# A change to a kernel

A Trainium2 kernel in raw Bass. Each change is traced through the code before it is run; then its result is given, and at the end why.

## The inputs

The reference program's inputs, by name, type and shape:

~~~text
L0_attn_x: float32 [4, 2048, 256]
L0_attn_wq: float32 [256, 256]
L0_attn_bq: float32 [256]
L0_attn_wk: float32 [256, 256]
L0_attn_bk: float32 [256]
L0_attn_wv: float32 [256, 256]
L0_attn_bv: float32 [256]
L0_attn_wo: float32 [256, 256]
L0_attn_bo: float32 [256]
L0_ffn_Wg: float32 [8, 256, 256]
L0_ffn_Wu: float32 [8, 256, 256]
L0_ffn_Wd: float32 [8, 256, 256]
L0_ffn_Wr: float32 [256, 8]
L0_ffn_temperature: float32 [1]
~~~

## The kernel

This version passes the check below. Parts that the changes do not touch are left out, as marked.

~~~python
import math
from contextlib import ExitStack
import concourse.bass as bass
from concourse import mybir
F32 = mybir.dt.float32
F32R = mybir.dt.float32r
BF16 = mybir.dt.bfloat16
ALU = mybir.AluOpType
ACT = mybir.ActivationFunctionType
AX_X = mybir.AxisListType.X
P = 128
B, S, D = 4, 2048, 256
H, HD = 16, 16
E, I = 8, 256
KT = D // P
TILE = 512
BLOCKS = TILE // P
TILES_B = S // TILE
TILES = B * TILES_B
G = 4
GROUPS_B = H // G
GROUPS = B * GROUPS_B
VW = 2 * HD
EPS = 1e-5
LOW = -3.0e38
def wait_apart(engine, sem, value, passed):
    engine.wait_ge(sem, value)
    engine.sem_inc(passed, 1)
class Tally:
    def __init__(self, sem, per_tile):
        self.sem, self.per_tile, self.count = sem, per_tile, 0
# ... lines 32 to 48 left out
def ln_root(dve, chain, tile, small, var_ready, std_ready):
    var, std, rec, tmp = (small[:, n, :] for n in range(4))
    dve.wait_ge(var_ready, tile + 1)
    dve.wait_ge(std_ready, tile + 1)
    chain.up(dve.reciprocal(rec, std))
    chain.wait(dve, tile)
    chain.up(dve.tensor_tensor(tmp, var, rec, ALU.mult))
# ... lines 56 to 60 left out
    chain.up(dve.reciprocal(rec, tmp))
# ... lines 62 to 67 left out
def project(nc, ident, x_in, wq, bq, wk, bk, wv, bv, q_hi, q_lo, k_hi, k_lo, v_all):
    with ExitStack() as ctx:
        def sb(name, shape, dt=F32):
            return ctx.enter_context(nc.sbuf_tensor("pr_" + name, shape, dt))
        def sem(name):
            return ctx.enter_context(nc.semaphore("pr_" + name))
# ... lines 74 to 85 left out
        v_t = [sb(f"v{k}", [P, BLOCKS, H, VW]) for k in range(2)]
# ... lines 87 to 107 left out
        def _(sp):
# ... lines 109 to 113 left out
            for n in range(2):
                sp.dma_start(bv_row[:, n], bv.rearrange("(a n) -> a n", a=1).to_broadcast([P, D])).then_inc(consts, 16)
# ... lines 116 to 119 left out
            def store(b, t, j, k):
                sp.wait_ge(lo_ready, t * 4 + 4)
                sp.wait_ge(v_ready, t * 2 + 4)
                rows, cols = bass.ds(b * D, D), bass.ds(j * (2 * TILE) + k * TILE, TILE)
                for dram, tile, m in ((q_hi, qk_h, 0), (q_lo, qk_l, 0), (k_hi, qk_h, 2), (k_lo, qk_l, 2)):
                    sp.dma_start(dram[rows, cols].rearrange("(m p) n -> p m n", p=P),
                                 tile[k][:, m:m + 2].bitcast(F32)).then_inc(stored[k], 16)
                for i in range(BLOCKS):
                    sp.dma_start(
                        v_all[bass.ds(b * GROUPS_B, GROUPS_B),
                              bass.ds(j * (2 * TILE) + (k * TILE + i * P), P), :].rearrange("g p n -> p g n"),
                        v_t[k][:, i].rearrange("p (g h) n -> p g (h n)", h=G)).then_inc(stored[k], 16)
            def pair(b, j, load):
                for k in range(2):
                    t = b * TILES_B + j * 2 + k
                    if load:
                        sp.wait_ge(xn_ready, t * BLOCKS + BLOCKS)
                        sp.dma_start(x_t[k][:], x_in[bass.ds(b * S + j * (2 * TILE) + (k + 2) * TILE, TILE), :].rearrange(
                            "(j p) d -> p j d", p=P)).then_inc(x_landed[k], 16)
                    store(b, t, j, k)
            with sp.Fori(0, B - 1) as b:
                with sp.Fori(0, TILES_B // 2) as j:
                    pair(b, j, True)
            for j in range(TILES_B // 2):
                pair(B - 1, j, j < TILES_B // 2 - 1)
            for k in range(2):
                sp.wait_ge(stored[k], 16 * STORES * (TILES // 2 + 1))
        @block.gpsimd
        def _(pool):
            for k in range(2):
                pool.memset(v_t[k][:], 1.0).then_inc(ones, 1)
            with pool.Fori(0, B) as b:
                with pool.Fori(0, TILES_B // 2) as j:
                    for k in range(2):
                        t = b * TILES_B + j * 2 + k
                        n = b * (TILES_B // 2) + j
# ... lines 156 to 161 left out
        def _(act):
# ... lines 163 to 169 left out
            def with_bias(t, k, nth, after):
                act.wait_ge(stored[k], nth * (16 * STORES) + 16 * STORES)
                for m in range(4):
# ... lines 173 to 175 left out
                    if m == 1 and after:
                        root(t + 1)
                if after:
# ... lines 179 to 183 left out
            with act.Fori(0, TILES // 2 - 1) as it:
                for k in range(2):
                    with_bias(it * 2 + k, k, it, True)
            for k in range(2):
                with_bias(TILES - 2 + k, k, TILES // 2 - 1, k == 0)
        @block.vector
        def _(dve):
# ... lines 191 to 198 left out
            def tile(t, k, nth, after):
                if after:
# ... lines 201 to 205 left out
                for m in range(2):
                    dve.wait_ge(v_psum, t * 2 + m + 1)
                    dve.tensor_tensor(
                        v_t[k][:, 2 * m:2 * m + 2, :, 0:HD].rearrange("p j h c -> p (j h) c"),
                        ps_v[m][:].rearrange("p j (h c) -> p (j h) c", c=HD),
                        bv_row[:].rearrange("p j (h c) -> p (j h) c", c=HD), ALU.add).then_inc(v_ready, 1)
# ... lines 212 to 215 left out
            with dve.Fori(0, TILES // 2 - 1) as it:
                for k in range(2):
                    tile(it * 2 + k, k, it, True)
            for k in range(2):
                tile(TILES - 2 + k, k, TILES // 2 - 1, k == 0)
        @block.tensor
        def _(pe):
            def transpose(t, k):
                pe.wait_ge(xn_ready, t * BLOCKS + BLOCKS)
                for m in range(KT):
                    for j in range(BLOCKS):
                        ins = pe.transpose(ps_T[m][:, j * P:(j + 1) * P], xn[k][:, j, m * P:(m + 1) * P], ident[:])
                    ins.then_inc(xT_psum, 1)
            def tile(t, k, after):
# ... lines 230 to 236 left out
                if after:
                    transpose(t + 1, 1 - k)
                for m in range(2):
                    pe.wait_ge(v_ready, t * 2 + m + 1)
                    for j in range(2):
                        for c in range(KT):
                            ins = pe.matmul(ps_v[m][:, j], xnT[k][:, c, (2 * m + j) * P:(2 * m + j + 1) * P],
                                            w_sb[:, 2, c], start=(c == 0), stop=(c == KT - 1))
                    ins.then_inc(v_psum, 1)
            pe.wait_ge(consts, 16 * 7)
            transpose(0, 0)
            with pe.Fori(0, TILES // 2 - 1) as it:
                for k in range(2):
                    tile(it * 2 + k, k, True)
            tile(TILES - 2, 0, True)
            tile(TILES - 1, 1, False)
UNITS = [(j, kb, max(0, kb - BLOCKS * j) * P) for j in reversed(range(TILES_B)) for kb in range(BLOCKS * (j + 1))]
LAST = {max(u for u, x in enumerate(UNITS) if x[0] == j): j for j in range(TILES_B)}
NU = len(UNITS)
AHEAD = 2
RING = 4
QB = S // P
LATER = 4
BANKS = 3
KMAX = P - 2
KSCORE = P
def max_items():
    items = []
    for j in reversed(range(TILES_B)):
        for h in range(0, G, 2):
            for head in (h, h + 1):
                items.append(("chunk", j, j, [(head, 3, 0, 4 * P)]))
                items.append(("chunk", j, j, [(head, 2, 0, 3 * P), (head, 0, 3 * P, P)]))
            pair = [(h, 1, 0, 2 * P), (h + 1, 1, 2 * P, 2 * P)]
            items += [("chunk", j, j, [x]) for x in pair] if (j, h) == (0, 0) else [("chunk", j, j, pair)]
        for c in reversed(range(j)):
            items += [("chunk", j, c, [(h, i, 0, TILE)]) for i in range(BLOCKS) for h in range(G)]
    for j in range(TILES_B):
        last = max(y for y, x in enumerate(items) if x[0] == "chunk" and x[1] == j)
        items.insert(min(last + 1 + LATER, len(items)), ("rows", j))
    return items
ITEMS = max_items()
NI = len(ITEMS)
# ... lines 280 to 285 stand in the diff
    def vector_time(y):
        return 900 if ITEMS[y][0] == "rows" else TILE + 120
    pieces = [w for u in UNITS for w in (2 * (TILE - u[2]), 2 * (TILE - u[2]), 4 * (TILE - u[2]))]
    whole, plan, at, done, spent = sum(vector_time(y) for _, y in items), [], 0, 0, 0
    for w in pieces:
        at += w
        piece = []
        while done < len(items) and (spent <= whole * at / (ITEMS_BY * sum(pieces)) or at == sum(pieces)):
            piece.append(items[done])
            spent += vector_time(items[done][1])
# ... lines 296 to 302 stand in the diff
        def sem(name):
            return ctx.enter_context(nc.semaphore("at_" + name))
        q_st = [sb(f"q{k}", [KSCORE, G, S], F32R) for k in range(2)]
        k_st = [sb(f"k{k}", [KSCORE, G, S], F32R) for k in range(2)]
        v_st = [sb(f"v{k}", [P, QB, G * VW]) for k in range(2)]
        probs = [sb(f"probs{r}", [P, G, TILE]) for r in range(RING)]
        mask = sb("mask", [P, P], BF16)
        ident16 = sb("ident16", [P, P], BF16)
        part = sb("part", [P, TILES_B, G, BLOCKS, TILES_B])
        row_max = sb("row_max", [P, G, BLOCKS])
        max_h = sb("max_h", [P, G * BLOCKS], F32R)
# ... lines 314 to 319 stand in the diff
        mask_zero = sem("mask_zero")
        passed_dve, passed_pool, passed_sp = sem("passed_dve"), sem("passed_pool"), sem("passed_sp")
        init = sem("init")
        landed = [[sem(f"landed{k}{c}") for c in range(TILES_B)] for k in range(2)]
        v_landed = [sem(f"v_landed{k}") for k in range(2)]
        item_psum = sem("item_psum")
        item_done = sem("item_done")
        max_step = sem("max_step")
        rows_saved = sem("rows_saved")
        rows_landed = [sem(f"rows_landed{j}") for j in range(TILES_B)]
        score_psum = sem("score_psum")
        exp_ready = sem("exp_ready")
        masked = sem("masked")
# ... lines 333 to 338 stand in the diff
        STORED = 2 * G * 16
        def load_quarter(sp, n, k, c):
            cols = slice(c * TILE, (c + 1) * TILE)
            rows = bass.ds(n * (G * HD), G * HD)
            for stack, halves in ((q_st[k], (q_hi, q_hi, q_lo, q_lo)), (k_st[k], (k_hi, k_lo, k_hi, k_lo))):
                for slot, dram in enumerate(halves):
                    sp.dma_start(stack[slot * HD:(slot + 1) * HD, :, cols].bitcast(F32),
                                 dram[rows, cols].rearrange("(h r) n -> r h n", r=HD)).then_inc(landed[k][c], 16)
        def load_v(sp, n, k):
            for c in range(TILES_B):
                sp.dma_start(v_st[k][:, c * BLOCKS:(c + 1) * BLOCKS],
                             v_all[bass.ds(n, 1), c * TILE:(c + 1) * TILE, :].rearrange(
                                 "a (i p) n -> p (a i) n", p=P)).then_inc(v_landed[k], 16)
        @block.sync
        def _(sp):
            def store_maxima(n, k, j):
                nth = n * TILES_B + (TILES_B - 1 - j)
                done = n * NI + (ITEMS.index(("rows", j)) + 1)
                wait_apart(sp, item_done, done, passed_sp)
                rows = bass.ds(n * P + j * (P // TILES_B), P // TILES_B)
                sp.dma_start(m_all[rows, :], max_rows[j * (P // TILES_B):(j + 1) * (P // TILES_B)].bitcast(F32)).then_inc(rows_saved, 16)
                wait_apart(sp, rows_saved, nth * 16 + 16 * (TILES_B + 1), passed_sp)
                sp.dma_start(q_st[k][KMAX:KSCORE, :, j * TILE:(j + 1) * TILE].bitcast(F32),
                             m_all[rows, :].rearrange("(a h i) n -> a h (i n)", a=2, h=G)).then_inc(rows_landed[j], 16)
            def next_quarter(n, k, c):
# ... lines 364 to 394 stand in the diff
            for n in range(2):
                for c in reversed(range(TILES_B)):
# ... lines 397 to 408 stand in the diff
        def _(pool):
            pool.memset(mask[:], 0.0).then_inc(mask_zero, 1)
            pool.wait_ge(mask_zero, 1)
            pool.affine_select(out=mask[:], in_=mask[:], compare_op=ALU.is_ge, fill=LOW,
                               base=0, pattern=[[-1, P]], channel_multiplier=1).then_inc(init, 1)
            with pool.Fori(0, GROUPS) as n:
                for u, (j, kb, first) in enumerate(UNITS):
                    if kb < BLOCKS * j:
                        continue
                    wait_apart(pool, exp_ready, n * (2 * NU) + 2 * (u + 1), passed_pool)
                    diagonal = probs[u % RING][:, :, first:first + P]
                    pool.affine_select(out=diagonal, in_=diagonal, compare_op=ALU.is_ge, fill=0.0, base=0,
                                       pattern=[[0, G], [1, P]], channel_multiplier=-1).then_inc(masked, 1)
        @block.scalar
        def _(act):
            def exponentials(n, u):
                _, _, first = UNITS[u]
                for half in range(2):
                    act.wait_ge(score_psum, n * (2 * NU) + 2 * u + half + 1)
                    act.activation(probs[u % RING][:, 2 * half:2 * half + 2, first:], ps_s[half][:, :, first:],
                                   ACT.Exp, scale=HD ** -0.5).then_inc(exp_ready, 1)
            def group(n, after=True):
                for u in range(NU):
                    if u + AHEAD < NU:
                        exponentials(n, u + AHEAD)
                    elif after:
                        exponentials(n + 1, u + AHEAD - NU)
                    if u in LAST:
                        j = LAST[u]
                        act.wait_ge(unit_done, n * NU + u + 1)
                        act.wait_ge(o_stored[j % 2], n * (2 * STORED) + STORED * ((TILES_B - 1 - j) // 2 + 1))
                        act.activation(o_sb[j % 2][:], ps_o[:], ACT.Copy).then_inc(o_ready, 1)
            act.sem_inc(o_ready, 1)
            for k in range(2):
                act.sem_inc(o_stored[k], STORED)
            for u in range(AHEAD):
                exponentials(0, u)
            with act.Fori(0, GROUPS - 1) as n:
                group(n)
            group(GROUPS - 1, after=False)
        @block.vector
        def _(dve):
            dve.sem_inc(rows_saved, 16 * TILES_B)
            dve.memset(neg_max[:], 0.0).then_inc(init, 1)
            dve.memset(part[:], LOW).then_inc(init, 1)
            dve.tensor_copy(ident16[:], ident[:]).then_inc(init, 1)
            for k in range(2):
# ... lines 456 to 463 stand in the diff
                        dve.wait_ge(rows_saved, n * (16 * TILES_B) + 16 * (TILES_B - j))
                        dve.wait_ge(item_psum, n * NI + y + 1)
                        dve.tensor_copy(max_rows[rows], ps_m[y % BANKS][rows, 0:P]).then_inc(item_done, 1)
                        continue
                    _, j, c, segments = item
                    dve.wait_ge(item_psum, n * NI + y + 1)
                    _, i, first, width = segments[0]
                    if width == segments[-1][3]:
                        h = segments[0][0]
                        dve.tensor_reduce(part[:, j, h:h + len(segments), i, c], ps_m[y % BANKS][:, first:first + len(segments) * width].rearrange(
                            "p (a n) -> p a n", n=width), AX_X, ALU.max).then_inc(item_done, 1)
                    else:
                        for h, i, first, width in segments:
                            ins = dve.tensor_reduce(part[:, j, h, i, c:c + 1], ps_m[y % BANKS][:, first:first + width], AX_X, ALU.max)
                        ins.then_inc(item_done, 1)
                    if y not in LAST_CHUNK:
                        continue
                    steps = n * (TILES_B * MAX_STEPS) + (TILES_B - 1 - j) * MAX_STEPS
                    dve.wait_ge(item_done, n * NI + y + 1)
                    dve.tensor_reduce(row_max[:].rearrange("p h i -> p (h i)"), part[:, j].rearrange("p h i c -> p (h i) c"), AX_X, ALU.max).then_inc(max_step, 1)
                    dve.wait_ge(max_step, steps + 1)
                    row = row_max[:].rearrange("p h i -> p (h i)")
                    dve.tensor_scalar(max_h[:], row, -1.0, None, ALU.mult).then_inc(max_step, 1)
                    dve.wait_ge(max_step, steps + 2)
# ... lines 488 to 493 stand in the diff
                j, kb, first = UNITS[u]
                if kb == 0 and half == 0:
                    pe.wait_ge(rows_landed[j], n * 16 + 16)
                if not very_first:
                    pe.wait_ge(exp_ready, n * (2 * NU) + (2 * u - 1 + half))
                for h in (2 * half, 2 * half + 1):
                    ins = pe.matmul(ps_s[half][:, h % 2, first:], k_st[k][:, h, kb * P:(kb + 1) * P],
                                    q_st[k][:, h, j * TILE + first:(j + 1) * TILE], start=True, stop=True)
                ins.then_inc(score_psum, 1)
            def item(n, k, pair, y):
                if y >= BANKS or not (isinstance(n, int) and n == 0):
                    pe.wait_ge(item_done, n * NI + (y - BANKS + 1))
                if ITEMS[y][0] == "rows":
                    j = ITEMS[y][1]
                    pe.wait_ge(max_step, n * (TILES_B * MAX_STEPS) + (TILES_B - j) * MAX_STEPS)
                    pe.transpose(ps_m[y % BANKS][:, 0:P], neg_max[:].rearrange("p j a n -> p (j a n)"), ident[:]).then_inc(item_psum, 1)
                    return
                _, j, c, segments = ITEMS[y]
                if j == TILES_B - 1 and segments[0][:2] == ((0, 3) if c == j else (0, 0)):
# ... lines 513 to 521 left out
            def times_v(n, k, pair, u):
                j, kb, first = UNITS[u]
                if u == 0:
                    pe.wait_ge(v_landed[k], pair * (16 * TILES_B) + 16 * TILES_B)
                if kb == 0:
                    pe.wait_ge(o_ready, n * TILES_B + (TILES_B - j))
                if kb >= BLOCKS * j:
                    pe.wait_ge(masked, n * (TILES_B * BLOCKS) + (TILES_B - 1 - j) * BLOCKS + kb - BLOCKS * j + 1)
                else:
                    pe.wait_ge(exp_ready, n * (2 * NU) + 2 * (u + 1))
                for h in range(G):
# ... lines 533 to 536 left out
            def group(n, k, pair, after=True):
                for u in range(NU):
                    for piece in range(3):
                        if piece == 2:
                            times_v(n, k, pair, u)
                        elif u + AHEAD < NU:
                            scores(n, k, u + AHEAD, piece)
                        elif after:
                            scores(n + 1, 1 - k, u + AHEAD - NU, piece)
                        for later, y in plan[3 * u + piece]:
                            if not later:
                                item(n, k, pair, y)
                            elif after:
                                item(n + 1, 1 - k, pair + k, y)
# ... lines 551 to 553 left out
            for u in range(AHEAD):
                for half in range(2):
                    scores(0, 0, u, half, very_first=u == 0)
            with pe.Fori(0, GROUPS // 2 - 1) as it:
                for k in range(2):
                    group(it * 2 + k, k, it)
            group(GROUPS - 2, 0, GROUPS // 2 - 1)
            group(GROUPS - 1, 1, GROUPS // 2 - 1, after=False)
# ... lines 562 to 565 left out
SE = SLICES // E
PASSES = ((0, 0), (0, 1), (1, 0))
STAGES = 4
HRING = 2 * SE
WEIGH_STEPS = 35
def feed(nc, ident, x_in, num_all, den_all, rec_all, wo, bo, wr, temperature, wg, wu, wd, out):
    with ExitStack() as ctx:
        def sb(name, shape, dt=F32):
            return ctx.enter_context(nc.sbuf_tensor("fe_" + name, shape, dt))
        def sem(name):
            return ctx.enter_context(nc.semaphore("fe_" + name))
        def ps(name, shape):
            return ctx.enter_context(nc.psum_tensor("fe_ps" + name, shape, F32))
        wo_sb = sb("wo", [P, KT, D])
        bo_row = sb("bo", [P, D])
        wr_sb = sb("wr", [P, KT, E])
        temp = sb("temp", [P, 1])
        temp_r = sb("temp_r", [P, 1])
# ... lines 584 to 590 stand in the diff
        stats = sb("stats", [P, BLOCKS, 6])
        moments = sb("moments", [P, BLOCKS, 2])
        small = sb("small", [P, 4, BLOCKS])
        x2 = sb("x2", [P, BLOCKS, D])
        x2_f = sb("x2f", [P, KT, TILE])
        x2_s = [[sb(f"x2s{k}{n}", [P, KT, TILE], F32R) for n in range(2)] for k in range(2)]
        z, den1, inh, zone, dist, fb, rest, top1, top2, order = (
            sb(name, [P, BLOCKS, E]) for name in "z den1 inh zone dist fb rest top1 top2 order".split())
        total, none = sb("total", [P, BLOCKS]), sb("none", [P, BLOCKS])
        w = [sb(f"w{k}", [P, BLOCKS, E]) for k in range(2)]
        silu = [sb(f"silu{k}", [P, TILE]) for k in range(2)]
        h_f = [sb(f"h_f{k}", [P, TILE]) for k in range(2)]
        h_s = [[sb(f"h{r}{n}", [P, TILE], F32R) for n in range(2)] for r in range(HRING)]
        ps_x = [ps(f"x{m}", [P, TILE]) for m in range(2)]
        ps_g = [ps(f"g{m}", [P, TILE]) for m in range(2)]
        ps_u = [ps(f"u{m}", [P, TILE]) for m in range(2)]
        ps_d = [ps(f"d{m}", [P, 2, D]) for m in range(2)]
        logits = ps_x[0][:, 0:BLOCKS * E].rearrange("p (j e) -> p j e", e=E)
# ... lines 609 to 612 left out
        x_landed, num_landed, den_landed = sem("x_landed"), sem("num_landed"), sem("den_landed")
        rec_ready = sem("rec_ready")
        rec_saved = sem("rec_saved")
        rec_landed = sem("rec_landed")
# ... lines 617 to 621 left out
        passed, passed_pool, passed_sp = sem("passed"), sem("passed_pool"), sem("passed_sp")
# ... lines 623 to 625 left out
        x2_split = sem("x2_split")
        r_psum = sem("r_psum")
        step_sem = sem("step")
        z_ready, exps = sem("z_ready"), sem("exps")
        w_ready = sem("w_ready")
        gu_psum = sem("gu_psum")
        silu_ready = sem("silu_ready")
        h_ready = sem("h_ready")
        h_high = sem("h_high")
        h_low = sem("h_low")
        down_psum = sem("down_psum")
        added = sem("added")
        out_stored = [sem(f"out_stored{k}") for k in range(2)]
        block = ctx.enter_context(nc.Block())
        PAIRS = TILES // 2 - 1
        @block.sync
        def _(sp):
            def load(b, i, t):
# ... lines 644 to 662 stand in the diff
            sp.dma_start(wo_sb[:], wo.rearrange("(k p) n -> p k n", p=P)).then_inc(consts, 16)
            sp.dma_start(bo_row[:], bo.rearrange("(a n) -> a n", a=1).to_broadcast([P, D])).then_inc(consts, 16)
# ... lines 665 to 686 stand in the diff
            for k in range(2):
                sp.wait_ge(out_stored[k], 16 * (TILES // 2))
        @block.gpsimd
        def _(pool):
            def divided(t):
                pool.wait_ge(x_landed, t * 16 + 16)
                pool.tensor_tensor(x_t[:], x_t[:], bo_row[:].unsqueeze(1).to_broadcast([P, BLOCKS, D]),
                                   ALU.add).then_inc(xb_ready, 1)
                pool.wait_ge(num_landed, t * 16 + 16)
                pool.wait_ge(rec_landed, t * (16 * H) + 16 * H)
                for c in range(KT):
                    pool.tensor_tensor(num[:, c], num[:, c], rec[:, c], ALU.mult).then_inc(att_ready, 1)
            def split(t, k):
                for c in range(KT):
                    wait_apart(pool, xT_ready, t * KT + c + 1, passed_pool)
                    pool.tensor_copy(x2_s[k][0][:, c], x2_f[:, c]).then_inc(x2_split, 1)
                    pool.wait_ge(x2_split, t * (2 * KT) + 2 * c + 1)
                    pool.tensor_tensor(x2_s[k][1][:, c], x2_f[:, c], x2_s[k][0][:, c].bitcast(F32), ALU.subtract).then_inc(x2_split, 1)
# ... lines 705 to 716 left out
            with pool.Fori(0, PAIRS) as it:
                for k in range(2):
                    t = it * 2 + (k + 2)
# ... lines 720 to 722 left out
        def _(act):
# ... lines 724 to 740 left out
            def tile(t, k, very_first=False, after=True):
                for s in range(SLICES):
                    act.wait_ge(gu_psum, t * SLICES + s + 1)
                    act.activation(silu[s % 2][:], ps_g[s % 2][:], ACT.Silu).then_inc(silu_ready, 1)
                    if very_first and s < E - STAGES:
                        high(s + STAGES)
                    if not after:
# ... lines 748 to 758 left out
            high(1)
            transposed(0)
            exp_z(0)
            exp_dist(0, 0)
            high(2)
            high(3)
            tile(0, 0, very_first=True)
            with act.Fori(0, PAIRS) as it:
                for k in range(2):
                    tile(it * 2 + (k + 1), 1 - k)
            tile(TILES - 1, 1, after=False)
        @block.vector
        def _(dve):
            chain = Tally(chain_sem, LN_CHAIN)
            step = Tally(step_sem, WEIGH_STEPS)
            tt, ts = dve.tensor_tensor, dve.tensor_scalar
            def do(t, instruction):
                step.up(instruction)
# ... lines 777 to 785 stand in the diff
                    dve.wait_ge(out_stored[k], stored * 16)
                for m in range(2):
                    dve.wait_ge(y_psum, t * 2 + m + 1)
                    tt(x1[k][:, 2 * m:2 * m + 2], ps_x[m][:].rearrange("p (j d) -> p j d", d=D),
                       x_t[:, 2 * m:2 * m + 2], ALU.add).then_inc(x1_ready, 1)
            def logits_out(t):
                dve.wait_ge(r_psum, t + 1)
                ts(z[:], logits, temp_r[:, 0:1], None, ALU.mult).then_inc(z_ready, 1)
            def distance(t):
                step.start()
                dve.wait_ge(exps, t * 3 + 1)
                do(t, ts(den1[:], den1[:], 1.0, None, ALU.add))
                do(t, dve.reciprocal(inh[:], den1[:]))
                do(t, ts(zone[:], inh[:], LOWER, None, ALU.is_ge))
                do(t, dve.scalar_tensor_tensor(out=zone[:], in0=inh[:], scalar=UPPER, in1=zone[:], op0=ALU.is_le, op1=ALU.mult))
                do(t, ts(inh[:], inh[:], CENTER, None, ALU.subtract))
                dve.scalar_tensor_tensor(out=dist[:], in0=inh[:], scalar=-1.0, in1=inh[:], op0=ALU.mult, op1=ALU.max).then_inc(z_ready, 1)
            def largest(t, mask):
# ... lines 804 to 820 left out
            def normalise(t, x):
                do(t, dve.tensor_reduce(total[:], x[:], AX_X, ALU.add))
                do(t, ts(total[:], total[:], 1e-8, None, ALU.max))
                do(t, dve.reciprocal(total[:], total[:]))
# ... lines 825 to 833 left out
            def hidden(t, s, very_first):
                g, r = t * SLICES + s, s % HRING
                if not (very_first and s < 2):
# ... lines 837 to 840 left out
                if s % SE == 0 and not (very_first and s < HRING):
# ... lines 842 to 845 left out
            def add_expert(t, k, e, very_first=False):
                for m in range(2):
                    dve.wait_ge(down_psum, t * (2 * E) + 2 * e + m + 1)
                    if not (very_first and e == 0):
                        dve.wait_ge(added, t * (2 * E) + 2 * e + m - 1)
                    for j in (2 * m, 2 * m + 1):
                        ins = dve.scalar_tensor_tensor(out=x1[k][:, j], in0=ps_d[m][:, j % 2], scalar=w[k][:, j, e:e + 1],
                                                       in1=x1[k][:, j], op0=ALU.mult, op1=ALU.add)
                    ins.then_inc(added, 1)
            def tile(t, k, stored, very_first=False, after=True):
                for s in range(SLICES):
                    hidden(t, s, very_first)
                    if s == 1 and not very_first:
                        add_expert(t - 1, 1 - k, E - 1)
                    if s >= 3 and s % 2 == 1:
                        add_expert(t, k, (s - 3) // 2, very_first)
                    if s == 0:
                        fallback(t)
                    if s == 2:
# ... lines 865 to 872 stand in the diff
                        dve.wait_ge(x1_ready, t * 2 + 4)
                        chain.start()
                        ln_variance(dve, chain, t + 1, passed, x1[1 - k], stats, moments, small, var_ready)
                    if s == 8:
                        ln_root(dve, chain, t + 1, small, var_ready, std_ready)
                        chain.end()
                        ln_scale(dve, x1[1 - k], moments, small, x2, x2_ready)
                    if s == 13:
                        logits_out(t + 1)
                    if s == 14:
                        distance(t + 1)
                    if s == 15:
                        zone_weights(t + 1, 1 - k)
            dve.wait_ge(consts, 16 * 4)
            dve.reciprocal(temp_r[:], temp[:]).then_inc(w_ready, 1)
# ... lines 888 to 894 stand in the diff
            ln_variance(dve, chain, 0, passed, x1[0], stats, moments, small, var_ready)
            ln_root(dve, chain, 0, small, var_ready, std_ready)
            chain.end()
            ln_scale(dve, x1[0], moments, small, x2, x2_ready)
# ... lines 899 to 904 stand in the diff
                    tile(it * 2 + (k + 1), 1 - k, it + 1)
            tile(TILES - 1, 1, None, after=False)
            add_expert(TILES - 1, 1, E - 1)
        @block.tensor
        def _(pe):
            def project_out(t):
                if not isinstance(t, int) or t > 0:
                    pe.wait_ge(z_ready, t * 2 - 1)
                pe.wait_ge(att_ready, t * KT + KT)
                for m in range(2):
                    for j in range(2):
                        first = (2 * m + j) * P
                        for c in range(KT):
                            ins = pe.matmul(ps_x[m][:, j * D:(j + 1) * D], num[:, c, first:first + P], wo_sb[:, c],
                                            start=c == 0, stop=c == KT - 1)
                    ins.then_inc(y_psum, 1)
            def transpose(t):
                pe.wait_ge(x2_ready, t * BLOCKS + BLOCKS)
                for m in range(KT):
                    for j in range(BLOCKS):
                        ins = pe.transpose(ps_x[m][:, j * P:(j + 1) * P], x2[:, j, m * P:(m + 1) * P], ident[:])
# ... lines 926 to 933 left out
            def gate_up(t, k, s, very_first=False):
# ... lines 935 to 937 left out
                if very_first and s % SE == 0:
                    pe.wait_ge(low_ready, e + 1)
                if not (very_first and s < 2):
# ... lines 941 to 947 left out
            def down(t, e, very_first):
                pe.wait_ge(h_low, t * SLICES + SE * (e + 1))
                for m in range(2):
                    if not (very_first and e == 0):
# ... lines 952 to 959 left out
            def tile(t, k, very_first=False, after=True):
                for e in range(E):
                    for s in range(SE * (e + 1), SE * (e + 2)):
                        if s < SLICES:
                            gate_up(t, k, s, very_first)
                        elif after:
                            gate_up(t + 1, 1 - k, s - SLICES)
                    if after and e == 1:
                        project_out(t + 1)
                    if after and e == 4:
                        transpose(t + 1)
                    if after and e == 5:
                        router(t + 1)
                    down(t, e, very_first)
            pe.wait_ge(consts, 16 * 4)
            project_out(0)
            transpose(0)
            router(0)
            for s in range(SE):
                gate_up(0, 0, s, very_first=True)
            tile(0, 0, very_first=True)
            with pe.Fori(0, PAIRS) as it:
                for k in range(2):
                    tile(it * 2 + (k + 1), 1 - k)
            tile(TILES - 1, 1, after=False)
def build(nc, x, wq, bq, wk, bk, wv, bv, wo, bo, wg, wu, wd, wr, temperature, out):
    def scratch(name, shape):
        return nc.dram_tensor(name, shape, F32, kind="Internal").ap()
# ... lines 988 to 994 stand in the diff
        ident = ctx.enter_context(nc.sbuf_tensor("ident", [P, P], F32))
        made = ctx.enter_context(nc.semaphore("ident_made"))
        with nc.Block() as block:
            @block.gpsimd
            def _(pool):
                pool.memset(ident[:], 0.0).then_inc(made, 1)
                pool.wait_ge(made, 1)
                pool.affine_select(out=ident[:], in_=ident[:], compare_op=ALU.not_equal, fill=1.0, base=0,
# ... lines 1003 to 1009 stand in the diff
def kernel(**inputs):
    import numpy as _np
    import concourse.bacc as _bacc
    from concourse import mybir as _mybir
    from concourse.bass_utils import run_bass_kernel_spmd as _run
    nc = _bacc.Bacc("TRN2", target_bir_lowering=False, num_devices=1)
    arrays, args = {}, []
    for name in _INS:
        a = _np.ascontiguousarray(inputs[name])
        arrays[f"in_{name}_dram"] = a
        args.append(nc.dram_tensor(f"in_{name}_dram", a.shape, _mybir.dt.from_np(a.dtype), kind="ExternalInput").ap())
    args.append(nc.dram_tensor("out_0_dram", (B, S, D), _mybir.dt.float32, kind="ExternalOutput").ap())
    build(nc, *args)
    r = _run(nc, [arrays], core_ids=[0])
    return r.results[0]["out_0_dram"]
~~~

## The check

Each version is built for the chip and then run in the instruction-level simulator with its race detector on. The run must end, and the outputs must be finite and agree with the reference within bounds. A version can fail by a data race, a semaphore race, a deadlock, NaN or inf, wrong values, a read of memory that it has not written, or a refusal by the build. The simulator fills memory that was never written with NaN and refuses most reads of bytes that still belong to an earlier tile. The race detector takes semaphore waits and drains, with what follows from them, as order. Queue order serves between TensorE's matmuls and transposes, except in the row-tile case below; on another engine it does not order a compute instruction's write after an earlier compute instruction's read, whatever the distance. It also counts as data races, when nothing orders them, two engines on one PSUM bank and 32-partition quadrant, reads included; two matmuls from different row tiles of one tiling mode into one bank and quadrant; and two Pool instructions in which different Q7 cores both read or both write the same 16 partitions, the cores being counted from each operand's start partition. A wait on an engine's compute instruction covers its earlier compute instructions. Most reads of SBUF or PSUM bytes last written under another tensor's name are refused, padding included.

## Change 1, to the kernel above

~~~diff
--- before.py
+++ after.py
@@ -280,6 +280,7 @@
 FIRST_ROWS = ITEMS.index(("rows", TILES_B - 1)) + 1
 LAST_CHUNK = {max(y for y, x in enumerate(ITEMS) if x[0] == "chunk" and x[1] == j): j for j in range(TILES_B)}
 assert NI % BANKS == 0
+RECIPROCALS = ITEMS.index(("rows", 1)) - 1
 ITEMS_BY = 0.93
 def item_plan():
     items = [(0, y) for y in range(FIRST_ROWS, NI)] + [(1, y) for y in range(FIRST_ROWS)]
@@ -296,7 +297,9 @@
             done += 1
         plan.append(piece)
     return plan
-def attend(nc, ident, q_hi, q_lo, k_hi, k_lo, v_all, m_all, num_all, den_all):
+def sums(dram, n):
+    return dram[bass.ds(n * G, G), :].rearrange("h (a n) -> (h a) n", n=G * S // P)
+def attend(nc, ident, q_hi, q_lo, k_hi, k_lo, v_all, m_all, num_all, den_all, rec_all):
     with ExitStack() as ctx:
         def sb(name, shape, dt=F32):
             return ctx.enter_context(nc.sbuf_tensor("at_" + name, shape, dt))
@@ -314,6 +317,7 @@
         neg_max = sb("neg_max", [P, TILES_B, 2, G * BLOCKS])
         max_rows = sb("max_rows", [P, P], F32R)
         o_sb = [sb(f"o{k}", [P, TILE]) for k in range(2)]
+        den = sb("den", [P, G * S // P])
         ps_s = [ctx.enter_context(nc.psum_tensor(f"at_pss{m}", [P, 2, TILE], F32)) for m in range(2)]
         ps_m = [ctx.enter_context(nc.psum_tensor(f"at_psm{m}", [P, TILE], F32)) for m in range(BANKS)]
         ps_o = ctx.enter_context(nc.psum_tensor("at_pso", [P, TILE], F32))
@@ -333,6 +337,8 @@
         unit_done = sem("unit_done")
         o_ready = sem("o_ready")
         o_stored = [sem(f"o_stored{k}") for k in range(2)]
+        den_landed = sem("den_landed")
+        rec_ready, rec_saved = sem("rec_ready"), sem("rec_saved")
         block = ctx.enter_context(nc.Block())
         QUARTER = 8 * 16
         MAX_STEPS = 4
@@ -364,31 +370,44 @@
                 last = max(u for u, x in enumerate(UNITS) if x[0] == c)
                 wait_apart(sp, score_psum, n * (2 * NU) + 2 * (last + 1), passed_sp)
                 load_quarter(sp, n + 2, k, c)
-            def store_output(n, b, g, j):
+            def store_output(n, j):
                 wait_apart(sp, o_ready, n * TILES_B + (TILES_B - j + 1), passed_sp)
                 for h in range(G):
                     sp.dma_start(num_all[bass.ds(n * (G * HD) + h * HD, HD), j * TILE:(j + 1) * TILE],
                                  o_sb[j % 2][h * VW:h * VW + HD]).then_inc(o_stored[j % 2], 16)
-                    sp.dma_start(den_all[bass.ds(b * (TILES_B * H) + (j * H + g * G + h), 1), :],
+                    sp.dma_start(den_all[bass.ds(n * G + h, 1), j * TILE:(j + 1) * TILE],
                                  o_sb[j % 2][h * VW + HD:h * VW + HD + 1]).then_inc(o_stored[j % 2], 16)
-            def group(n, k, b, g, load=True, after=True):
+            def load_sums(n):
+                for m in range(2):
+                    wait_apart(sp, o_stored[m], n * (2 * STORED) + 3 * STORED, passed_sp)
+                if not isinstance(n, int) or n > 0:
+                    wait_apart(sp, rec_saved, n * 16, passed_sp)
+                sp.dma_start(den[:], sums(den_all, n)).then_inc(den_landed, 16)
+            def store_reciprocals(n):
+                wait_apart(sp, rec_ready, n + 1, passed_sp)
+                sp.dma_start(sums(rec_all, n), den[:]).then_inc(rec_saved, 16)
+            def group(n, k, load=True, after=True, very_first=False):
                 store_maxima(n, k, 2)
                 if load:
                     next_quarter(n, k, 3)
-                store_output(n, b, g, 3)
+                store_output(n, 3)
+                if not very_first:
+                    load_sums(n - 1)
                 store_maxima(n, k, 1)
                 store_maxima(n, k, 0)
                 if load:
                     next_quarter(n, k, 2)
-                store_output(n, b, g, 2)
+                store_output(n, 2)
+                if not very_first:
+                    store_reciprocals(n - 1)
                 if load:
                     next_quarter(n, k, 1)
                 if after:
                     store_maxima(n + 1, 1 - k, 3)
-                store_output(n, b, g, 1)
+                store_output(n, 1)
                 if load:
                     next_quarter(n, k, 0)
-                store_output(n, b, g, 0)
+                store_output(n, 0)
                 if load:
                     load_v(sp, n + 2, k)
             sp.wait_ge(init, 8)
@@ -397,12 +416,14 @@
                     load_quarter(sp, n, n, c)
                 load_v(sp, n, n)
             store_maxima(0, 0, 3)
-            with sp.Fori(0, B - 1) as b:
-                for g in range(GROUPS_B):
-                    group(b * GROUPS_B + g, g % 2, b, g)
-            for g in range(GROUPS_B):
-                last = g >= GROUPS_B - 2
-                group((B - 1) * GROUPS_B + g, g % 2, B - 1, g, load=not last, after=g < GROUPS_B - 1)
+            group(0, 0, very_first=True)
+            group(1, 1)
+            with sp.Fori(1, GROUPS // 2 - 1) as it:
+                for k in range(2):
+                    group(it * 2 + k, k)
+            group(GROUPS - 2, 0, load=False)
+            group(GROUPS - 1, 1, load=False, after=False)
+            sp.wait_ge(rec_saved, 16 * (GROUPS - 1))
             for k in range(2):
                 sp.wait_ge(o_stored[k], STORED * (2 * GROUPS + 1))
         @block.gpsimd
@@ -456,8 +477,11 @@
                 dve.memset(q_st[k][4 * HD:, :, :].bitcast(F32), 0.0).then_inc(init, 1)
                 dve.memset(k_st[k][4 * HD:, :, :].bitcast(F32), 1.0).then_inc(init, 1)
             dve.wait_ge(init, 8)
-            with dve.Fori(0, GROUPS) as n:
+            def group(n, very_first=False):
                 for y, item in enumerate(ITEMS):
+                    if y == RECIPROCALS and not very_first:
+                        dve.wait_ge(den_landed, n * 16)
+                        dve.reciprocal(den[:], den[:]).then_inc(rec_ready, 1)
                     if item[0] == "rows":
                         j = item[1]
                         rows = slice(j * (P // TILES_B), (j + 1) * (P // TILES_B))
@@ -488,6 +512,9 @@
                     dve.tensor_copy(neg_max[:, j, 0], max_h[:].bitcast(F32)).then_inc(max_step, 1)
                     dve.scalar_tensor_tensor(out=neg_max[:, j, 1], in0=row, scalar=-1.0, in1=max_h[:].bitcast(F32),
                                              op0=ALU.mult, op1=ALU.subtract).then_inc(max_step, 1)
+            group(0, very_first=True)
+            with dve.Fori(1, GROUPS) as n:
+                group(n)
         @block.tensor
         def _(pe):
             def scores(n, k, u, half, very_first=False):
@@ -584,7 +611,7 @@
         stage = [sb(f"stage{n}", [P, 3, KT, I]) for n in range(STAGES)]
         w_ex = [sb(f"w_ex{n}", [P, E, 3, KT, I], F32R) for n in range(2)]
         num = sb("num", [P, KT, TILE])
-        den = sb("den", [P, H * TILE // P])
+        den = sb("den", [P, G * S // P])
         rec = sb("rec", [P, KT, TILE])
         x_t = sb("x", [P, BLOCKS, D])
         x1 = [sb(f"x1{k}", [P, BLOCKS, D]) for k in range(2)]
@@ -644,19 +671,13 @@
                 if not isinstance(t, int) or t > 0:
                     sp.wait_ge(x1_ready, t * 2)
                     sp.wait_ge(y_psum, t * 2)
-                heads = bass.ds(t * H, H)
-                sp.dma_start(den[:], den_all[heads, :].rearrange("h (a n) -> (h a) n", n=H * TILE // P)).then_inc(den_landed, 16)
+                for h in range(H):
+                    row = (h * HD) % P
+                    sp.dma_start(rec[row:row + HD, h * HD // P, :],
+                                 rec_all[bass.ds(b * H + h, 1), i * TILE:(i + 1) * TILE].to_broadcast([HD, TILE])).then_inc(rec_landed, 16)
                 sp.dma_start(num[:], num_all[bass.ds(b * D, D), i * TILE:(i + 1) * TILE].rearrange(
                     "(c p) n -> p c n", p=P)).then_inc(num_landed, 16)
                 sp.dma_start(x_t[:], x_in[bass.ds(t * TILE, TILE), :].rearrange("(j p) d -> p j d", p=P)).then_inc(x_landed, 16)
-            def spread(t):
-                sp.wait_ge(rec_ready, t + 1)
-                sp.dma_start(rec_all[bass.ds(t * H, H), :].rearrange("h (a n) -> (h a) n", n=H * TILE // P), den[:]).then_inc(rec_saved, 16)
-                sp.wait_ge(rec_saved, t * 16 + 16)
-                for h in range(H):
-                    row = (h * HD) % P
-                    sp.dma_start(rec[row:row + HD, h * HD // P, :],
-                                 rec_all[bass.ds(t * H + h, 1), :].to_broadcast([HD, TILE])).then_inc(rec_landed, 16)
             def store(t, k):
                 sp.wait_ge(added, t * (2 * E) + 2 * E)
                 sp.dma_start(out[bass.ds(t * TILE, TILE), :].rearrange("(j p) d -> p j d", p=P), x1[k][:]).then_inc(out_stored[k], 16)
@@ -665,22 +686,23 @@
             sp.dma_start(wr_sb[:], wr.rearrange("(k p) n -> p k n", p=P)).then_inc(consts, 16)
             sp.dma_start(temp[:], temperature.rearrange("(a n) -> a n", a=1).to_broadcast([P, 1])).then_inc(consts, 16)
             load(0, 0, 0)
-            spread(0)
+            sp.dma_start(den[:], sums(den_all, GROUPS - 1)).then_inc(den_landed, 16)
             for e in range(E):
                 if e >= STAGES:
                     sp.wait_ge(low_ready, e - STAGES + 1)
                 for n, matrix in enumerate((wg, wu, wd)):
                     sp.dma_start(stage[e % STAGES][:, n], matrix[e].rearrange("(c p) i -> p c i", p=P)).then_inc(staged[e % STAGES], 16)
+            sp.wait_ge(rec_ready, 1)
+            sp.dma_start(sums(rec_all, GROUPS - 1), den[:]).then_inc(rec_saved, 16)
+            sp.wait_ge(rec_saved, 16)
             for t in range(1, TILES_B):
                 load(0, t, t)
-                spread(t)
                 if t >= 2:
                     store(t - 2, t % 2)
             with sp.Fori(1, B) as b:
                 for i in range(TILES_B):
                     t = b * TILES_B + i
                     load(b, i, t)
-                    spread(t)
                     store(t - 2, i % 2)
             for t in (TILES - 2, TILES - 1):
                 store(t, t % 2)
@@ -777,9 +799,6 @@
                 step.wait(dve, t)
             def over(column):
                 return column.unsqueeze(2).to_broadcast([P, BLOCKS, E])
-            def divisor(t):
-                dve.wait_ge(den_landed, t * 16 + 16)
-                dve.reciprocal(den[:], den[:]).then_inc(rec_ready, 1)
             def residual(t, k, stored):
                 dve.wait_ge(xb_ready, t + 1)
                 if stored is not None:
@@ -865,8 +884,6 @@
                         weights(t, k)
                     if not after:
                         continue
-                    if s == 0:
-                        divisor(t + 1)
                     if s == 6:
                         residual(t + 1, 1 - k, stored)
                     if s == 7:
@@ -888,7 +905,6 @@
             for e in range(E):
                 dve.memset(order[:, :, e], float(E - e)).then_inc(w_ready, 1)
             dve.wait_ge(w_ready, E + 1)
-            divisor(0)
             residual(0, 0, None)
             dve.wait_ge(x1_ready, 2)
             chain.start()
@@ -899,6 +915,8 @@
             logits_out(0)
             distance(0)
             zone_weights(0, 0)
+            dve.wait_ge(den_landed, 16)
+            dve.reciprocal(den[:], den[:]).then_inc(rec_ready, 1)
             tile(0, 0, None, very_first=True)
             with dve.Fori(0, PAIRS) as it:
                 for k in range(2):
@@ -988,7 +1006,7 @@
     q_hi, q_lo, k_hi, k_lo = (scratch(name, (B * D, S)) for name in ("q_hi", "q_lo", "k_hi", "k_lo"))
     v_all = scratch("v_all", (B * GROUPS_B, S, G * VW))
     num_all = scratch("num_all", (B * D, S))
-    den_all, rec_all = (scratch(name, (TILES * H, TILE)) for name in ("den_all", "rec_all"))
+    den_all, rec_all = (scratch(name, (B * H, S)) for name in ("den_all", "rec_all"))
     m_all = scratch("m_all", (GROUPS * P, P))
     x_in, y_out = x.rearrange("b s d -> (b s) d"), out.rearrange("b s d -> (b s) d")
     with ExitStack() as ctx:
@@ -1003,7 +1021,7 @@
                                    pattern=[[-1, P]], channel_multiplier=1).then_inc(made, 1)
                 pool.wait_ge(made, 2)
         project(nc, ident, x_in, wq, bq, wk, bk, wv, bv, q_hi, q_lo, k_hi, k_lo, v_all)
-        attend(nc, ident, q_hi, q_lo, k_hi, k_lo, v_all, m_all, num_all, den_all)
+        attend(nc, ident, q_hi, q_lo, k_hi, k_lo, v_all, m_all, num_all, den_all, rec_all)
         feed(nc, ident, x_in, num_all, den_all, rec_all, wo, bo, wr, temperature, wg, wu, wd, y_out)
 _INS = ["L0_attn_x", "L0_attn_wq", "L0_attn_bq", "L0_attn_wk", "L0_attn_bk", "L0_attn_wv", "L0_attn_bv",
         "L0_attn_wo", "L0_attn_bo", "L0_ffn_Wg", "L0_ffn_Wu", "L0_ffn_Wd", "L0_ffn_Wr", "L0_ffn_temperature"]
~~~

### Trace

1. The hunks, in order.
 - `RECIPROCALS = ITEMS.index(("rows", 1)) - 1`: a position in the item list.
 - `sums(dram, n)`: a 128-row view of four DRAM rows; `attend` gains `rec_all`.
 - `den` [128, 64] fp32 in `attend`; semaphores `den_landed`, `rec_ready`, `rec_saved`.
 - SP in `attend`: new `den_all` indexing, `load_sums`, `store_reciprocals`, loop reshaped into 0, 1, pairs, 14, 15.
 - VectorE in `attend`: loop body becomes `group(n)`, with a reciprocal at one item.
 - `feed`: `den` is now written `G * S // P`, still 64 columns; `load` broadcasts `rec` straight from DRAM; `spread` and `divisor` go; group 15 alone is done there.
 - `build`: `den_all` and `rec_all` become (64, 2048).

2. Shapes. G*S//P = 4*2048/128 = 64. `dram[bass.ds(n * G, G), :]` is [4, 2048]; "h (a n) -> (h a) n" with n=64 gives a=32. The h step, 2048, equals 32*64, so (h a) is one dim of 128 rows, matching `den`. The last group starts at row 60 and ends at 64, inside B*H = 64. The store writes row n*4+h, columns j*512 onward, [1, 512] from `o_sb`. With n = b*4+g, row n*4+h is b*16+g*4+h, the row that `rec_all[bass.ds(b * H + h, 1), ...]` reads, head index 4g+h. The `num_all` layout, row n*64+h*16, agrees. The extra 256 bytes per partition are small. Names `at_den` and `fe_den` differ.

3. SP loop coverage in `attend`. `Fori(1, 7)` with k in 0, 1 gives n = 2..13; with 0, 1, 14, 15 that is all sixteen, k = n%2 throughout. Loads occur for n ≤ 13, reaching n+2 = 15. `after` is false only at 15. The `store_output` count per group is unchanged, so the closing wait STORED*33 still equals 1 + 2*16 parts.

4. Does `load_sums(n-1)` read finished sums? With p = n-1 it waits `o_stored[m]` ≥ p*256+384. ScalarE seeds 128, and each group adds two stores of 128 on each m, so after group p the count is 128+256(p+1) = 256p+384. For m=0 nothing later has been issued: `store_output(n, 2)` follows. For m=1, `store_output(n, 3)` is already in flight; could its increments make up the count?

5. That store waited on `o_ready` ≥ 4n+2, the copy for j=3 of group n. Before that copy ScalarE executed `act.wait_ge(o_stored[j % 2], n * (2 * STORED) + ...)` with 256n+128 = 256p+384. So the threshold was reached before any of the newer DMAs was issued; no mixture is possible. The full 16 per DMA is counted, which the Trainium skill's page on DMA requires for landed data. The suspicion closes on the ScalarE wait.

6. Reuse of `at_den`. In group 1, p=0 is an int, so no `rec_saved` wait; den lands, `den_landed`=16. VectorE in group 1 waits 16, inverts, `rec_ready`=1. `store_reciprocals(0)` waits 1 and raises `rec_saved` to 16. Group 2: p=1, wait `rec_saved` ≥ 16, so the overwriting load follows the earlier read. A middle group, n=8: load p=7 waits 112, seven stores; VectorE waits 128, eight loads; store waits 8. Group 15: load p=14 waits 224; VectorE waits 240; the store takes `rec_saved` to 240, the final wait 16*15. Each increment comes after the preceding wait passed, so no semaphore race. The in-place VectorE reciprocal is fp32 SBUF to SBUF, whose bytes the DMA wrote in full.

7. Can VectorE stop at RECIPROCALS before PE has produced j=3? Items: 58, 42, 26 and 11 chunks for j=3, 2, 1, 0, 137 in all. Rows are inserted at final indices 62, 105, 132, 140; NI=141, divisible by 3. FIRST_ROWS=63, RECIPROCALS=131. VectorE holds before item 131, when item 130 is done; PE may still issue 131, 132, 133 and stalls at 134, which wants `item_done` n*141+132.

8. Place in the plan: total time is 137*632+4*900 = 90184. Items 63..130 are 67 chunks and one row, 43244. Item 131 needs at ≥ 43244*0.93*139264/90184, about 62100. The j=3 units end at 8*7424 = 59392; unit 16 adds 1024, 1024, 2048, ending at 63488. So item 131 follows `times_v` of unit 16, after unit 15 and even after its wait on `o_ready` n*4+2. When PE can stall, the j=3 output copy is already complete.

9. The rest of the path to `den_landed`: SP must pass `store_maxima(n, 2)` (item 105, earlier than 131), `next_quarter(n, 3)` (scores of unit 15, issued at u=13), `store_output(n, 3)`, and DMAs already in flight from group n-1. None needs item 131. `store_maxima(n, 1)`, which needs item 132, is after the load in SP order. `store_reciprocals` comes after `store_maxima(n, 0)`, so VectorE has long passed 131. No cycle.

10. VectorE `group(0, very_first=True)`: all waits become ints, such as `rows_saved` 16*(4-j), and skip the reciprocal; `Fori(1, GROUPS)` covers 1..15. The added reciprocal touches only `den`, no operand of its neighbours, and sits ahead of its item's own `item_psum` wait. The PSUM pattern is untouched.

11. `feed`, first tile. `load(0, 0, 0)` reads `rec_all` rows 0..15, groups 0..3, stored in `attend` and covered by the final `rec_saved` wait before the block closes. Sixteen DMAs give 256 on `rec_landed`; Pool waits t*256+256. Equal.

12. `spread` carried a wait on `rec_ready`; does anything now protect `rec` from being overwritten while Pool reads it? `load(t)` waits `y_psum` ≥ 2t, raised by `project_out(t-1)`, which waited `att_ready` (t-1)*KT+KT, raised by Pool's multiplications that read `rec`. The chain orders every reader before the new broadcast, and keeps one tile's `rec_landed` increments in flight at a time.

13. Group 15 in `feed`. The sums load raises `den_landed` to 16; VectorE waits 16 after `zone_weights(0, 0)` and raises `rec_ready` to 1; SP waits 1 after staging, stores, and waits `rec_saved` 16. Rows 60..63 are first read by `load(3, 0, 12)`, later on SP. Reads for b=0, 1, 2 stay in rows 0..47.

14. Could SP's staging loop hold that up in a cycle? It waits up to `low_ready` 4. ScalarE's `high(3)` follows `exp_dist(0, 0)`, which needs VectorE's `distance(0)`, which needs `project_out(0)` and Pool's `divided(0)`; their inputs are now all issued by `load(0, 0, 0)`. VectorE's new wait needs only the DMA issued before staging. The Pool lines for the low halves are left out, but the staging waits are the old ones and VectorE no longer depends on `spread(0)`. `load(0, 1, 1)` then needs `x1_ready` 2 and `y_psum` 2, both from tile 0's prologue.

15. Removed `divisor(t + 1)` took the waits on per-tile `den_landed` and the `rec_ready` increments with it; their partners, the `den` DMA in `load` and the wait in `spread`, are also removed. `den1` in `distance` is a separate tensor, and the reciprocal is not counted in `step`, so WEIGH_STEPS holds.

16. Weighing: no fault survives. The riskiest access is the `load_sums` read of `den_all` while newer stores share `o_stored[1]`; ScalarE's wait for 256n+128 before the j=3 copy closes it. Second is the VectorE hold at item 131, closed by the plan placing it after unit 16. Remaining doubt is in the lines left out. The forecast is that the version passes.

Verdict before the run: it passes the check (chance of passing: 89 in 100).

### Result

The version passed the check.

## Why change 1 passed

A near version deadlocked:

~~~text
DeadlockException: Deadlock detected!
simulate(): machine quiescent with 25 timeline(s) still parked — deadlock:
  Core 0: DVE waits for SP, SP waits for DVE.
  The program has branches, so an instruction said to be still to come may never run.
  Core 0: DVE is stuck at I-3461 (Reciprocal, kernel.py:484): at_den_landed (Sem150) is 0 and must be >= 16. SP I-1153 (DMACopy, kernel.py:385) would add 16, but comes 23 instructions after I-1126, where SP is stuck; 4 more instructions would add to it.
  Core 0: SP is stuck at I-1126 (EventSemaphore, just before kernel.py:365): at_item_done (Sem136) is 221 and must be >= 247. DVE I-3117 (TensorReduce, kernel.p
~~~

From that version to this one:

~~~diff
--- before.py
+++ after.py
@@ -259,5 +259,4 @@
 LATER = 4
 BANKS = 3
-RECIPROCALS = 80
 KMAX = P - 2
 KSCORE = P
@@ -282,4 +281,5 @@
 LAST_CHUNK = {max(y for y, x in enumerate(ITEMS) if x[0] == "chunk" and x[1] == j): j for j in range(TILES_B)}
 assert NI % BANKS == 0
+RECIPROCALS = ITEMS.index(("rows", 1)) - 1
 ITEMS_BY = 0.93
 def item_plan():
@@ -380,10 +380,10 @@
             def load_sums(n):
                 for m in range(2):
-                    sp.wait_ge(o_stored[m], n * (2 * STORED) + 3 * STORED)
+                    wait_apart(sp, o_stored[m], n * (2 * STORED) + 3 * STORED, passed_sp)
                 if not isinstance(n, int) or n > 0:
                     wait_apart(sp, rec_saved, n * 16, passed_sp)
                 sp.dma_start(den[:], sums(den_all, n)).then_inc(den_landed, 16)
             def store_reciprocals(n):
-                sp.wait_ge(rec_ready, n + 1)
+                wait_apart(sp, rec_ready, n + 1, passed_sp)
                 sp.dma_start(sums(rec_all, n), den[:]).then_inc(rec_saved, 16)
             def group(n, k, load=True, after=True, very_first=False):
~~~

The easiest place to break is the VectorE hold `dve.wait_ge(den_landed, n * 16)` inside the item loop. `load_sums(n - 1)`, which feeds it, stands in SP's queue behind `store_maxima(n, k, 2)`, and that waits for the VectorE copy of item 105, at `item_done` n*141+106. The hold must therefore come after item 105. `RECIPROCALS = ITEMS.index(("rows", 1)) - 1` gives 131: after row 2's item at 105, before row 1's at 132.

The near version had `RECIPROCALS = 80`. In group 1 VectorE stopped with 141+80 = 221 items done, while SP needed 141+106 = 247. These are the message's two values. `at_den_landed` was 0, wanting 16, and the load that adds it, I-1153, came after the blocked I-1126. The rule is from the code: each engine's in-order stream must not place a wait ahead of the step its partner's signal depends on.

The load also needs `store_output(n, 3)`. PE puts item 131 after `times_v` of unit 16, whose `o_ready` wait of 4n+2 already needs the j=3 copy. `o_stored` cannot mix stores, since ScalarE waits for 256n+128 before that copy.

The trace in hindsight. The forecast was right. Step 9 decided it: `store_maxima(n, 2)` is "item 105, earlier than 131", the order that the near version broke; steps 7 and 8 supply the indices and the plan. Recounting gives 137 chunks, 141 items, rows at 62, 105, 132 and 140, the 90184 and 43244 times, about 62100, and 240 for the last `rec_saved`. Step 14 rested partly on Pool's left-out low-half lines, as it says, and on ScalarE and VectorE bodies that are also left out. The result settles in the simulator the doubts on `feed` staging, the shared `o_stored[1]` and reuse of `at_den`. What the chip would do is not run.

To carry over. When a wait for a DMA result is put into an engine's item loop, list every wait ahead of that DMA in the issuing queue, and check that each one needs only items that precede the new wait. Recount the wait's index from the generated item list.
